# A change to a kernel

A Trainium2 kernel in raw Bass. Each change is traced through the code before it is run; then its result is given, and at the end why.

## The inputs

From the reference program:

~~~python
kernel_name = 'mk_decoder_postln_d2_seqx_r8_577a51'
~~~

The reference program's inputs, by name, type and shape:

~~~text
x: float32 [8, 256, 128]
ctx_1024: float32 [8, 512, 128]
L0_attn_ln_att_g: float32 [128]
L0_attn_ln_att_b: float32 [128]
L0_attn_ln_ffn_g: float32 [128]
L0_attn_ln_ffn_b: float32 [128]
L0_attn_att_time_decay: float32 [128]
L0_attn_att_time_first: float32 [128]
L0_attn_att_mix_k: float32 [128]
L0_attn_att_mix_v: float32 [128]
L0_attn_att_mix_r: float32 [128]
L0_attn_att_wk: float32 [128, 128]
L0_attn_att_wv: float32 [128, 128]
L0_attn_att_wr: float32 [128, 128]
L0_attn_att_wo: float32 [128, 128]
L0_attn_ffn_mix_k: float32 [128]
L0_attn_ffn_mix_r: float32 [128]
L0_attn_ffn_wk: float32 [128, 512]
L0_attn_ffn_wv: float32 [512, 128]
L0_attn_ffn_wr: float32 [128, 128]
L0_xattn_q_w: float32 [128, 128]
L0_xattn_k_w: float32 [128, 128]
L0_xattn_norm_w: float32 [128]
L0_xattn_gate_w: float32 [128, 128]
L0_xattn_gate_b: float32 [128]
L0_ffn_Wr: float32 [8, 128]
L0_ffn_W1: float32 [8, 128, 512]
L0_ffn_b1: float32 [8, 512]
L0_ffn_Wo: float32 [512, 128]
L0_ffn_bo: float32 [128]
L0_ffn_gamma: float32 [128]
L0_ffn_beta: float32 [128]
L1_attn_W_attn: float32 [128, 384]
L1_attn_b_attn: float32 [384]
L1_attn_W_proj: float32 [128, 128]
L1_attn_b_proj: float32 [128]
L1_xattn_Wq: float32 [1024, 128]
L1_xattn_bq: float32 [1024]
L1_xattn_Wk: float32 [1024, 128]
L1_xattn_bk: float32 [1024]
L1_xattn_Wv: float32 [1024, 128]
L1_xattn_bv: float32 [1024]
L1_xattn_Wo: float32 [128, 1024]
L1_ffn_Wr: float32 [128, 8]
L1_ffn_br: float32 [8]
L1_ffn_W1: float32 [8, 128, 512]
L1_ffn_b1: float32 [8, 512]
L1_ffn_W2: float32 [8, 512, 128]
L1_ffn_b2: float32 [8, 128]
~~~

## The kernel

This version passes the check below. Parts that the changes do not touch are left out, as marked.

~~~python
from contextlib import ExitStack
import concourse.bass as bass
from concourse import mybir
F32 = mybir.dt.float32
BF16 = mybir.dt.bfloat16
U32 = mybir.dt.uint32
ALU = mybir.AluOpType
ACT = mybir.ActivationFunctionType
AX = mybir.AxisListType
P = 128
D = 128
BATCH, SEQ, CTX = 8, 256, 512
GROUP = 2
ITERS = BATCH // GROUP
TOK = GROUP * SEQ
# ... lines 16 to 19 left out
LIN = 512
HT = LIN // P
E = 8
# ... lines 23 to 25 left out
XH, DK = 16, 64
PAIRS = XH // 2
CAP = max(1, int(SEQ / E * 1.25))
# ... lines 29 to 31 left out
R_LNG, R_LNB, R_FLNG, R_FLNB, R_DECAY, R_FIRST, R_MK, R_MV, R_MR, R_FMK, R_FMR, R_NORMW = range(12)
R_BATT = 12
R_BQ = 14
R_BK = R_BQ + PAIRS
R_BV = R_BK + PAIRS
R_B1 = R_BV + PAIRS
R_B2 = R_B1 + E * HT
N_COL = R_B2 + E
# ... lines 40 to 52 left out
):
    with ExitStack() as stack:
        def sb(name, shape, dt=F32):
            return stack.enter_context(nc.sbuf_tensor(name, shape, dt))
        def semaphore(name):
            return stack.enter_context(nc.semaphore(name))
        wk, wv, wr, wo = (sb(n, [P, D]) for n in ("wk", "wv", "wr", "wo"))
        fwk = sb("fwk", [P, LIN])
        fwv = sb("fwv", [P, HT, D])
        fwr = sb("fwr", [P, D])
# ... lines 63 to 77 left out
        cols = sb("cols", [P, N_COL])
        decay_w = sb("decay_w", [P, 1])
# ... lines 80 to 84 left out
        ident = sb("ident", [P, P])
# ... lines 86 to 88 left out
        before = sb("before", [P, P], BF16)
# ... lines 90 to 97 left out
        neg_half = sb("neg_half", [P, TT])
        eps_ln = sb("eps_ln", [P, TT])
        eps_rms = sb("eps_rms", [P, TT])
        eps_post = sb("eps_post", [P, TT])
        arena = sb("arena", [P, 17 * TOK])
        class Carve:
            def __init__(self):
                self.at = 0
            def __call__(self, *shape, parts=P):
                n = 1
                for k in shape:
                    n *= k
                view = arena[0:parts, self.at:self.at + n]
                self.at += n
                assert self.at <= 17 * TOK
                if len(shape) == 2:
                    return view.rearrange("p (a b) -> p a b", b=shape[1])
# ... lines 115 to 121 stand in the diff
        pick_f = setup(E, P, parts=E)
        X0 = sb("X0", [P, TT, D])
        X1 = sb("X1", [P, TT, D])
        X = sb("X", [P, TT, D])
        Y = sb("Y", [P, TT, D])
        NHAT = sb("NHAT", [P, TT, D])
# ... lines 128 to 131 left out
        mv = sb("mv", [P, TT, 2])
# ... lines 133 to 145 stand in the diff
        junk = sb("junk", [P, D])
        ssq = sb("ssq", [P, TT])
        nT = sb("nT", [P, TOK])
        nTok = sb("nTok", [P, TT, D])
        qpT = sb("qpT", [P, TOK])
        alpha = sb("alpha", [P, TT, D])
# ... lines 152 to 164 left out
        qT, kT = sb("qT", [P, TOK]), sb("kT", [P, TOK])
        V = sb("V", [P, TT, D])
# ... lines 167 to 174 left out
        O = sb("O", [P, TT, D])
        OT = sb("OT", [P, TOK])
# ... lines 177 to 189 left out
        disp = mix_c(TT, SLOTS)
# ... lines 191 to 200 stand in the diff
        def tiles(i):
            return ps[:, i, :].rearrange("p (t d) -> p t d", t=TT)
        def seqs(i):
            return ps[:, i, :].rearrange("p (b s) -> p b s", b=GROUP)
# ... lines 205 to 207 left out
        wT_ps = semaphore("wT_ps")
# ... lines 209 to 222 stand in the diff
        xT_ps, xT_ready = semaphore("xT_ps"), semaphore("xT_ready")
# ... lines 224 to 242 left out
        q_ready, k_ready = semaphore("q_ready"), semaphore("k_ready")
# ... lines 244 to 248 left out
        r1_ps, e1_arg, e1_exp = semaphore("r1_ps"), semaphore("e1_arg"), semaphore("e1_exp")
# ... lines 250 to 256 stand in the diff
            return v.rearrange("(a n) -> a n", a=1)
# ... lines 258 to 288 left out
        def col(i):
            return cols[:, i:i + 1]
# ... lines 291 to 300 left out
        out_v = out.rearrange("(i b) (t p) d -> i p (b t) d", b=GROUP, p=P)
        ctx_v = ctx_in.rearrange("(i b) (t p) d -> i p (b t) d", b=GROUP, p=P)
        def at(view, it):
            if isinstance(it, int):
                return view[it, :, :, :]
            return view[bass.ds(it, 1), :, :, :].squeeze(0)
        block = stack.enter_context(nc.Block())
        @block.sync
        def _(sp):
            def load_x(it):
                sp.dma_start(X0[:, :, :], at(x_v, it)).then_inc(x_loaded, 16)
            def load_ctx(it):
# ... lines 313 to 319 stand in the diff
            load_ctx(0)
            with sp.Fori(0, ITERS - 1) as it:
                sp.wait_ge(layer_done, it * LAYERS + 1)
                load_x(it + 1)
                sp.wait_ge(av_ps, it + 1)
# ... lines 325 to 327 left out
            sp.wait_ge(out_stored, 16 * ITERS + 1)
        @block.tensor
        def _(pe):
            def turn(src, b):
                for t in range(TT):
                    last = pe.transpose(ps[:, b, t * P:(t + 1) * P], src[:, t, :], ident[:, :])
                return last
            def turn_x(it, n, layers):
                pe.wait_ge(layer_done, it * LAYERS + layers)
                turn(X, 0).then_inc(xT_ps, 1)
                pe.wait_ge(xT_ready, it * 5 + n)
            def token_major(b, lhs, w, row=None):
                for t in range(TT):
                    o = ps[:, b, t * D:(t + 1) * D]
                    if row is not None:
                        pe.matmul(o, ones[0:1, :], row, start=True, stop=False)
                    last = pe.matmul(o, lhs[:, t * P:(t + 1) * P], w, start=row is None, stop=True)
                return last
# ... lines 346 to 354 left out
            for i in range(4):
# ... lines 356 to 360 left out
                else:
                    last = pe.matmul(o, ones[0:1, :], row_of((V_GAMMA, V_BETA, V_NORMW)[i - 1]),
# ... lines 363 to 391 stand in the diff
                for g in range(2):
                    for i in range(4):
                        last = pe.transpose(ps[:, 6 + g, i * P:(i + 1) * P], ctx[:, 4 * g + i, :], ident[:, :])
                    last.then_inc(ctxT_ps, 1)
                turn_x(it, 1, 1)
                token_major(2, XT, gwT[:, :], row_of(V_GATEB)).then_inc(gate_ps, 1)
                pe.wait_ge(nhat_ready, it + 1)
                turn(NHAT, 1).then_inc(nT_ps, 1)
                pe.wait_ge(nT_ready, it + 1)
                pe.matmul(bank(3), qk_fold[:, :], nT[:, :], start=True, stop=True).then_inc(qp_ps, 1)
# ... lines 402 to 538 left out
            def cross_attention(it):
# ... lines 540 to 627 left out
                with pe.Fori(0, PAIRS // 2 - 1) as jj:
                    pair(2 * jj + 1, 1)
                    pair(2 * jj + 2, 0)
# ... lines 631 to 643 stand in the diff
                    if t % QT:
# ... lines 645 to 650 stand in the diff
                        t = b * QT + tq
                        last = pe.matmul(ps[:, 3 + b, 0:SLOTS], X[:, t, :], disp[:, t, :], start=(tq == 0),
                                         stop=(tq == QT - 1))
                    last.then_inc(xb_ps, 1)
                pe.wait_ge(comb_ready, it + 1)
# ... lines 656 to 668 stand in the diff
                    last.then_inc(hid_ps, 1)
                def down(e):
                    pe.wait_ge(hid_ready, it * E + e + 1)
# ... lines 672 to 678 left out
                for e in range(E):
                    if e + 1 < E:
# ... lines 681 to 691 stand in the diff
                        pe.wait_ge(ysl_ready, it * GROUP + t // QT + 1)
                    for k in range(SB):
                        n = min(P, SLOTS - k * P)
# ... lines 695 to 707 stand in the diff
                return act.activation(dst, src, ACT.Copy)
# ... lines 709 to 712 left out
            for n, (src, dst) in enumerate(copies):
                act.wait_ge(wT_ps, n + 1)
                copy(dst, src).then_inc(wT_sb, 1)
            act.wait_ge(wT_sb, N_SETUP)
            act.activation(decay_e[:, :], col(R_DECAY), ACT.Exp).then_inc(cols_ready, 1)
            act.wait_ge(cols_ready, 5)
# ... lines 719 to 742 stand in the diff
# ... lines 743 to 747 left out
                for g in range(2):
                    act.wait_ge(ctxT_ps, it * 2 + g + 1)
                    copy(ctxT[:, g * 512:(g + 1) * 512], bank(6 + g)).then_inc(ctxT_ready, 1)
                x_turned(it, 1)
                act.wait_ge(nT_ps, it + 1)
                act.activation(nT[:, :], bank(1), ACT.Identity, scale=col(R_NORMW)).then_inc(nT_ready, 1)
                act.wait_ge(gate_ps, it + 1)
                act.activation(alpha[:, :, :], tiles(2), ACT.Sigmoid).then_inc(alpha_ready, 1)
                act.wait_ge(qp_ps, it + 1)
                act.activation(qpT[:, :], bank(3), ACT.Copy, scale=float(D) ** -0.5).then_inc(qp_ready, 1)
# ... lines 758 to 779 left out
            def sparse_attention(it):
# ... lines 781 to 791 left out
                def exps(hh, u):
                    act.wait_ge(s_max, it * NH + 2 * hh + u + 1)
                    for t in range(TT):
                        c = (t % QT) * KW
                        last = act.activation(SP_[:, u, t, :], ps[:, 2 * u + t // QT, c:c + KW], ACT.Exp,
                                              bias=snm[:, u, t:t + 1], accum_out=srs[:, u, t:t + 1])
# ... lines 798 to 812 left out
            def cross_attention(it):
                x_turned(it, 4)
                def queries(j, u, b):
                    act.wait_ge(q_ps, it * PAIRS + j + 1)
                    act.wait_ge(cols_ready, 5)
                    act.activation(QTs[:, u, :], bank(b), ACT.Identity, bias=bq_scaled[:, bass.ds(j, 1)],
                                   scale=float(DK) ** -0.5).then_inc(q_ready, 1)
                def keys(j, u, b, seq):
# ... lines 821 to 823 left out
                    act.activation(KTs[:, u, seq * CTX:(seq + 1) * CTX], bank(b), ACT.Identity,
                                   bias=cols[:, bass.ds(R_BK + j, 1)]).then_inc(k_ready, 1)
# ... lines 826 to 834 left out
                def pair(j, u, first=False, more=True):
                    for s in range(NS):
# ... lines 837 to 840 left out
                        if s % 2:
                            act.wait_ge(cT_ps, it * (NS * PAIRS) + j * NS + s + 1)
                            copy(cprobT[:, 1, :], bank(3)).then_inc(cT_odd, 1)
# ... lines 844 to 856 left out
                with act.Fori(0, PAIRS // 2 - 1) as jj:
                    pair(2 * jj + 1, 1)
# ... lines 859 to 900 stand in the diff
# ... lines 901 to 926 left out
            for dst, src in ((ident_bf, ident), (causal, causal_f), (before, before_f), (iota_e, iota_ei),
                             (iota_c, iota_ci)):
                pool.tensor_copy(dst[:, :], src[:, :])
# ... lines 930 to 940 stand in the diff
                pool.tensor_copy(wk_s[:, :], xwT[:, 1, bass.ds(j, 1), :])
# ... lines 942 to 958 stand in the diff
                pool.tensor_tensor(rstd[:, :], vare[:, :], neg_half[:, :], ALU.pow).then_inc(rms_ready, 1)
                pool.wait_ge(nhat_ready, it + 1)
# ... lines 961 to 990 stand in the diff
                dve.drain()
                for z, r in rows_of:
# ... lines 993 to 995 left out
                    last.then_inc(mix_ready, 1)
            dve.memset(hT[:, :, 0:1], 0.0).then_inc(out_stored, 1)
            dve.memset(o_max[:, :, 0:1], -1e38).then_inc(so_ready, 1)
            dve.memset(p_num[:, :, 0:1], 0.0).then_inc(so_ready, 1)
# ... lines 1000 to 1002 left out
            dve.tensor_scalar(decay_w[:, :], decay_e[:, :], -1.0, None, ALU.mult).then_inc(cols_ready, 1)
            dve.tensor_scalar(bq_scaled[:, :], cols[:, R_BQ:R_BQ + PAIRS], float(DK) ** -0.5, None, ALU.mult)\
                .then_inc(cols_ready, 1)
            dve.tensor_scalar(battq_scaled[:, :], col(R_BATT), float(HD) ** -0.5, None, ALU.mult)\
                .then_inc(cols_ready, 1)
# ... lines 1008 to 1071 stand in the diff
                    last = dve.tensor_scalar(NHAT[:, t, :], X[:, t, :], rstd[:, t:t + 1], None, ALU.mult)
# ... lines 1073 to 1078 left out
                dve.wait_ge(lg_exp, it * TT + TT)
# ... lines 1080 to 1085 stand in the diff
                dve.drain()
                dve.wait_ge(alpha_ready, it + 1)
                dve.tensor_tensor(Y[:, :, :], Y[:, :, :], alpha[:, :, :], ALU.mult)
                dve.drain()
# ... lines 1090 to 1096 stand in the diff
                dve.drain()
# ... lines 1098 to 1109 left out
                for e in range(E):
                    dve.wait_ge(pick_ps, it * E + e + 1)
                    dve.tensor_tensor(XE[:, e % 2, :], XT[:, :], bank(3 + e % 2), ALU.mult).then_inc(xe_ready, 1)
# ... lines 1113 to 1119 stand in the diff
                dve.tensor_tensor(X1[:, 0, :], X[:, 0, :], beta_bc[:, :], ALU.add)
                for t in range(1, TT):
                    dve.tensor_tensor(X1[:, t, :], X[:, t, :], beta_bc[:, :], ALU.add)
# ... lines 1123 to 1129 stand in the diff
                        .then_inc(qm_ready, 1)
                def row_max(hh, u):
                    dve.wait_ge(s_ps, it * NH + 2 * hh + u + 1)
                    dve.tensor_reduce(snm[:, u, :].rearrange("p (b t) -> p b t", b=GROUP),
                                      ps[:, 2 * u:2 * u + 2, 0:QT * KW].rearrange("p b (t k) -> p b t k", t=QT),
                                      AX.X, ALU.max, negate=True).then_inc(s_max, 1)
# ... lines 1136 to 1169 left out
                two_heads(NH // 2 - 1, False, False)
# ... lines 1171 to 1177 stand in the diff
                    dve.tensor_copy(Vx[u][:, seq * KT:(seq + 1) * KT, :], tiles(b)).then_inc(vx_ready, 1)
# ... lines 1179 to 1182 left out
                def turned(j, s):
                    dve.wait_ge(cT_ps, it * (NS * PAIRS) + j * NS + s + 1)
                    dve.tensor_copy(cprobT[:, 0, :], bank(2)).then_inc(cT_even, 1)
# ... lines 1186 to 1192 left out
                def add_projected(j, b):
                    dve.wait_ge(wo_ps, it * PAIRS + j + 1)
                    dve.tensor_tensor(X1[:, :, :], X1[:, :, :], tiles(b), ALU.add).then_inc(wo_added, 1)
# ... lines 1196 to 1215 left out
                dve.tensor_copy(X1[:, :, :], X[:, :, :]).then_inc(wo_added, 1)
# ... lines 1217 to 1224 left out
                pair(PAIRS - 1, 1, more=False)
# ... lines 1226 to 1233 stand in the diff
                for t in range(TT):
# ... lines 1235 to 1251 left out
                dve.tensor_reduce(esum[:, :], ex1[:, :, :], AX.X, ALU.add)
                dve.drain()
# ... lines 1254 to 1259 stand in the diff
                dve.drain()
# ... lines 1261 to 1268 left out
                dve.drain()
# ... lines 1270 to 1294 stand in the diff
    'L0_attn_att_mix_r', 'L0_attn_att_wk', 'L0_attn_att_wv', 'L0_attn_att_wr', 'L0_attn_att_wo',
# ... lines 1296 to 1317 left out
~~~

## The check

Each version is built for the chip and then run in the instruction-level simulator with its race detector on. The run must end, and the outputs must be finite and agree with the reference within bounds. A version can fail by a data race, a semaphore race, a deadlock, NaN or inf, wrong values, a read of memory that it has not written, or a refusal by the build. The simulator fills memory that was never written with NaN and refuses most reads of bytes that still belong to an earlier tile.

## Change 1, to the kernel above

~~~diff
--- before.py
+++ after.py
@@ -115,7 +115,7 @@
                 if len(shape) == 3:
                     return view.rearrange("p (a b c) -> p a b c", b=shape[1], c=shape[2])
                 return view
-        setup, rec_c, att_c, sparse_c, cross_c, mix_c = (Carve() for _ in range(6))
+        setup, att_c, sparse_c, cross_c, mix_c = (Carve() for _ in range(5))
         xw_raw = setup(4, PAIRS, D)
         causal_f, before_f = setup(P), setup(P)
         sparse_f = setup(QT, KW)
@@ -133,13 +133,8 @@
         vare = sb("vare", [P, TT])
         rstd = sb("rstd", [P, TT])
         hT = sb("hT", [P, GROUP, SEQ + 1])
-        dT = rec_c(GROUP, SEQ)
-        zk, zv, zr, kS, vS, rS = (rec_c(GROUP, SEQ) for _ in range(6))
         o_max, p_num, q_den = (sb(n, [P, GROUP, SEQ + 1]) for n in ("o_max", "p_num", "q_den"))
-        o_new = rec_c(GROUP, SEQ)
         w_bc = sb("w_bc", [P, SEQ])
-        ex = rec_c(4, GROUP, SEQ)
-        b2v, bv_, t_num, t_den, rec = (rec_c(GROUP, SEQ) for _ in range(5))
         big = sb("big", [P, HT, TOK])
         big2 = sb("big2", [P, HT, TOK])
         rf = sb("rf", [P, TT, D])
@@ -191,10 +186,18 @@
         comb = mix_c(TT, SLOTS)
         combT = mix_c(SB, TOK)
         xb = mix_c(GROUP, SLOTS)
-        hpre = mix_c(2, HT, GROUP * CAP)
         hid = mix_c(2, HT, GROUP * CAP)
         yT = mix_c(GROUP, SLOTS)
         ySl = mix_c(GROUP, SB, D)
+        def by_seq(view):
+            return view.rearrange("p (b s) -> p b s", b=GROUP)
+        def flat(view):
+            return view[:, :, :].rearrange("p t d -> p (t d)")
+        zk, zv, zr = by_seq(qT[:, :]), by_seq(kT[:, :]), by_seq(qpT[:, :])
+        dT, kS, vS = by_seq(OT[:, :]), by_seq(nT[:, :]), by_seq(flat(V))
+        rE, o_new, rec = by_seq(flat(O)), by_seq(flat(nTok)), by_seq(flat(alpha))
+        ex = [by_seq(big[:, i, :]) for i in range(4)]
+        b2v, bv_, t_num, t_den = (by_seq(big2[:, i, :]) for i in range(4))
         ps = stack.enter_context(nc.psum_tensor("ps", [P, 8, 512], F32))
         def bank(i):
             return ps[:, i, :]
@@ -209,14 +212,16 @@
         wT_sb = semaphore("wT_sb")
         cols_ready = semaphore("cols_ready")
         x_loaded, ctx_loaded, out_stored = (semaphore(n) for n in ("x_loaded", "ctx_loaded", "out_stored"))
-        LNS = 9
+        RNS, LNS = 3, 6
+        rvar_ready, rrstd_ready = semaphore("rvar_ready"), semaphore("rrstd_ready")
         var_ready, rstd_ready = semaphore("var_ready"), semaphore("rstd_ready")
+        p_ready, tnum_ready = semaphore("p_ready"), semaphore("tnum_ready")
         xhat_ready, hT_ps, hT_ready = semaphore("xhat_ready"), semaphore("hT_ps"), semaphore("hT_ready")
         mix_ready, kvr_ps, kvr_ready = semaphore("mix_ready"), semaphore("kvr_ps"), semaphore("kvr_ready")
         wkv_arg, wkv_exp = semaphore("wkv_arg"), semaphore("wkv_exp")
         b2v_ready, bv_ready, wkv_ready = semaphore("b2v_ready"), semaphore("bv_ready"), semaphore("wkv_ready")
         att_ps = semaphore("att_ps")
-        kf_ps, kf_relu, kf_ready = semaphore("kf_ps"), semaphore("kf_relu"), semaphore("kf_ready")
+        kf_ps, kf_ready = semaphore("kf_ps"), semaphore("kf_ready")
         rf_ps, rf_ready, ffn_ps = semaphore("rf_ps"), semaphore("rf_ready"), semaphore("ffn_ps")
         LAYERS = 6
         layer_done = semaphore("layer_done")
@@ -250,7 +255,7 @@
         two_hot, pos_ps, disp_ready = semaphore("two_hot"), semaphore("pos_ps"), semaphore("disp_ready")
         comb_ready, combT_ps, combT_ready = semaphore("comb_ready"), semaphore("combT_ps"), semaphore("combT_ready")
         xb_ps, xb_ready = semaphore("xb_ps"), semaphore("xb_ready")
-        hid_ps, hid_biased, hid_ready = (semaphore(n) for n in ("hid_ps", "hid_biased", "hid_ready"))
+        hid_ps, hid_ready = semaphore("hid_ps"), semaphore("hid_ready")
         y_ps, y_ready = semaphore("y_ps"), semaphore("y_ready")
         ysl_ps, ysl_ready, comb_ps = semaphore("ysl_ps"), semaphore("ysl_ready"), semaphore("comb_ps")
         def one_row(v):
@@ -313,7 +318,7 @@
                 sp.dma_start(ctx[:, :, :], at(ctx_v, it)).then_inc(ctx_loaded, 16)
             def store(it):
                 sp.wait_ge(layer_done, it * LAYERS + LAYERS)
-                sp.dma_start(at(out_v, it), X[:, :, :]).then_inc(out_stored, 16)
+                sp.dma_start(at(out_v, it), Y[:, :, :]).then_inc(out_stored, 16)
             load_x(0)
             for dst, src in loads:
                 sp.dma_start(dst, src).then_inc(weights_loaded, 16)
@@ -363,29 +368,38 @@
                                      start=True, stop=True)
                 last.then_inc(wT_ps, 1)
             pe.wait_ge(wT_sb, N_SETUP)
-            def recurrent(it):
-                pe.wait_ge(xhat_ready, it * 2 + 1)
-                turn(NHAT, 0).then_inc(hT_ps, 1)
-                for i, (z, w) in enumerate(((zk, wk), (zv, wv), (zr, wr))):
-                    pe.wait_ge(mix_ready, it * 5 + i + 1)
-                    pe.matmul(bank(1 + i), w[:, :], z[:, :, :], start=True, stop=True).then_inc(kvr_ps, 1)
-                pe.wait_ge(wkv_ready, it + 1)
-                y = rec[:, :, :].rearrange("p b s -> p (b s)")
-                token_major(4, y, wo[:, :]).then_inc(att_ps, 1)
-                pe.wait_ge(xhat_ready, it * 2 + 2)
-                turn(NHAT, 0).then_inc(hT_ps, 1)
-                pe.wait_ge(mix_ready, it * 5 + 4)
-                for h, b in enumerate((1, 2, 3, 5)):
+            def rec_turn(n, k):
+                pe.wait_ge(xhat_ready, n * 2 + k)
+                turn(NHAT, 5).then_inc(hT_ps, 1)
+            def rec_project(n):
+                for i, (z, w, b) in enumerate(((zk, wk, 6), (zv, wv, 7), (zr, wr, 5))):
+                    pe.wait_ge(mix_ready, n * 5 + i + 1)
+                    pe.matmul(bank(b), w[:, :], z[:, :, :], start=True, stop=True).then_inc(kvr_ps, 1)
+            def rec_attend(n):
+                pe.wait_ge(wkv_ready, n + 1)
+                token_major(6, rec[:, :, :].rearrange("p b s -> p (b s)"), wo[:, :]).then_inc(att_ps, 1)
+            def rec_feed(n):
+                pe.wait_ge(mix_ready, n * 5 + 4)
+                for h, b in enumerate((6, 7, 5, 6)):
+                    if h == 3:
+                        pe.wait_ge(kf_ready, n * HT + 1)
                     pe.matmul(bank(b), fwk[:, h * P:(h + 1) * P], zk[:, :, :], start=True, stop=True)\
                         .then_inc(kf_ps, 1)
-                pe.wait_ge(mix_ready, it * 5 + 5)
-                token_major(6, zr[:, :, :].rearrange("p b s -> p (b s)"), fwr[:, :]).then_inc(rf_ps, 1)
-                pe.wait_ge(kf_ready, it * HT + HT)
+                pe.wait_ge(mix_ready, n * 5 + 5)
+                pe.wait_ge(kf_ready, n * HT + 2)
+                token_major(7, zr[:, :, :].rearrange("p b s -> p (b s)"), fwr[:, :]).then_inc(rf_ps, 1)
+                pe.wait_ge(kf_ready, n * HT + HT)
                 for t in range(TT):
                     for h in range(HT):
-                        last = pe.matmul(ps[:, 7, t * D:(t + 1) * D], big2[:, h, t * P:(t + 1) * P],
+                        last = pe.matmul(ps[:, 5, t * D:(t + 1) * D], big2[:, h, t * P:(t + 1) * P],
                                          fwv[:, h, :], start=(h == 0), stop=(h == HT - 1))
                 last.then_inc(ffn_ps, 1)
+            def recurrent(n):
+                rec_turn(n, 1)
+                rec_project(n)
+                rec_attend(n)
+                rec_turn(n, 2)
+                rec_feed(n)
             def memory(it):
                 pe.wait_ge(layer_done, it * LAYERS + 1)
                 pe.wait_ge(ctx_loaded, it * 16 + 16)
@@ -631,13 +645,15 @@
                 pair(PAIRS - 1, 1, more=False)
                 turn_context(PAIRS - 1)
                 project_out(PAIRS - 1, 7)
-            def mixture_top2(it):
+            def mixture_top2(it, more=True):
                 turn_x(it, 5, 5)
                 for t in range(TT):
                     o = ps[:, 1, t * E:(t + 1) * E]
                     pe.matmul(o, ones[0:1, :], rows[0:1, V_BR:V_BR + E], start=True, stop=False)
                     last = pe.matmul(o, XT[:, t * P:(t + 1) * P], wr1[:, :], start=False, stop=True)
                 last.then_inc(r1_ps, 1)
+                if more:
+                    rec_turn(it + 1, 1)
                 pe.wait_ge(two_hot, it + 1)
                 for t in range(TT):
                     o = ps[:, 2, t * E:(t + 1) * E]
@@ -645,6 +661,8 @@
                         pe.matmul(o, ones_bf[:, :], A_bf[:, t - 1, :], start=True, stop=False)
                     last = pe.matmul(o, before[:, :], A_bf[:, t, :], start=(t % QT == 0), stop=True)
                 last.then_inc(pos_ps, 1)
+                if more:
+                    rec_project(it + 1)
                 pe.wait_ge(disp_ready, it + 1)
                 for b in range(GROUP):
                     for tq in range(QT):
@@ -656,13 +674,12 @@
                 for t in range(TT):
                     for k in range(SB):
                         n = min(P, SLOTS - k * P)
-                        last = pe.transpose(ps[0:n, 5 + k, t * P:(t + 1) * P], comb[:, t, k * P:k * P + n], ident[:, :])
+                        last = pe.transpose(ps[0:n, k, t * P:(t + 1) * P], comb[:, t, k * P:k * P + n], ident[:, :])
                 last.then_inc(combT_ps, 1)
                 pe.wait_ge(xb_ready, it * GROUP + GROUP)
+                pe.wait_ge(combT_ready, it + 1)
                 W = GROUP * CAP
                 def up(e):
-                    if e >= 2:
-                        pe.wait_ge(hid_biased, it * E + e - 1)
                     for h in range(HT):
                         last = pe.matmul(ps[:, e % 2, h * W:(h + 1) * W], w1b[:, e, h * P:(h + 1) * P],
                                          xb[:, :, e * CAP:(e + 1) * CAP], start=True, stop=True)
@@ -681,11 +698,10 @@
                         up(e + 1)
                     down(e)
                 pe.wait_ge(y_ready, it * E + E)
-                pe.wait_ge(combT_ready, it + 1)
                 for b in range(GROUP):
                     for k in range(SB):
                         n = min(P, SLOTS - k * P)
-                        last = pe.transpose(ps[0:n, 5 + b, k * D:(k + 1) * D], yT[:, b, k * P:k * P + n], ident[:, :])
+                        last = pe.transpose(ps[0:n, b, k * D:(k + 1) * D], yT[:, b, k * P:k * P + n], ident[:, :])
                     last.then_inc(ysl_ps, 1)
                 for t in range(TT):
                     if t % QT == 0:
@@ -695,13 +711,20 @@
                         last = pe.matmul(ps[:, 4, t * D:(t + 1) * D], combT[0:n, k, t * P:(t + 1) * P],
                                          ySl[0:n, t // QT, k, :], start=(k == 0), stop=(k == SB - 1))
                 last.then_inc(comb_ps, 1)
-            with pe.Fori(0, ITERS) as it:
-                recurrent(it)
+                if more:
+                    rec_attend(it + 1)
+                    rec_turn(it + 1, 2)
+                    rec_feed(it + 1)
+            def group(it, more=True):
                 memory(it)
                 mixture_top1(it)
                 sparse_attention(it)
                 cross_attention(it)
-                mixture_top2(it)
+                mixture_top2(it, more)
+            recurrent(0)
+            with pe.Fori(0, ITERS - 1) as it:
+                group(it)
+            group(ITERS - 1, more=False)
         @block.scalar
         def _(act):
             def copy(dst, src):
@@ -719,24 +742,28 @@
             def x_turned(it, n):
                 act.wait_ge(xT_ps, it * 5 + n)
                 copy(XT[:, :], bank(0)).then_inc(xT_ready, 1)
-            def recurrent(it):
-                act.wait_ge(hT_ps, it * 2 + 1)
-                act.activation(hT[:, :, 1:SEQ + 1], seqs(0), ACT.Identity, bias=col(R_LNB), scale=col(R_LNG))\
+            def rec_turned(n, k, scale, shift):
+                act.wait_ge(hT_ps, n * 2 + k)
+                act.activation(hT[:, :, 1:SEQ + 1], seqs(5), ACT.Identity, bias=col(shift), scale=col(scale))\
                     .then_inc(hT_ready, 1)
-                for i, (dst, f) in enumerate(((kS, ACT.Copy), (vS, ACT.Copy), (rS, ACT.Sigmoid))):
-                    act.wait_ge(kvr_ps, it * 3 + i + 1)
-                    act.activation(dst[:, :, :], seqs(1 + i), f).then_inc(kvr_ready, 1)
+            def rec_projected(n):
+                for i, (dst, f, b, scale) in enumerate(((kS, ACT.Copy, 6, 1.0), (vS, ACT.Copy, 7, 1.0),
+                                                        (rE, ACT.Exp, 5, -1.0))):
+                    act.wait_ge(kvr_ps, n * 3 + i + 1)
+                    act.activation(dst[:, :, :], seqs(b), f, scale=scale).then_inc(kvr_ready, 1)
+            def rec_exp(n, i):
+                act.wait_ge(wkv_arg, n * 4 + i + 1)
+                act.activation(ex[i][:, :, :], ex[i][:, :, :], ACT.Exp).then_inc(wkv_exp, 1)
+            def rec_gate(n):
+                act.wait_ge(rf_ps, n + 1)
+                act.activation(rf[:, :, :], tiles(7), ACT.Sigmoid).then_inc(rf_ready, 1)
+            def recurrent(n):
+                rec_turned(n, 1, R_LNG, R_LNB)
+                rec_projected(n)
                 for i in range(4):
-                    act.wait_ge(wkv_arg, it * 4 + i + 1)
-                    act.activation(ex[:, i, :, :], ex[:, i, :, :], ACT.Exp).then_inc(wkv_exp, 1)
-                act.wait_ge(hT_ps, it * 2 + 2)
-                act.activation(hT[:, :, 1:SEQ + 1], seqs(0), ACT.Identity, bias=col(R_FLNB), scale=col(R_FLNG))\
-                    .then_inc(hT_ready, 1)
-                for h, b in enumerate((1, 2, 3, 5)):
-                    act.wait_ge(kf_ps, it * HT + h + 1)
-                    act.activation(big[:, h, :], bank(b), ACT.Relu).then_inc(kf_relu, 1)
-                act.wait_ge(rf_ps, it + 1)
-                act.activation(rf[:, :, :], tiles(6), ACT.Sigmoid).then_inc(rf_ready, 1)
+                    rec_exp(n, i)
+                rec_turned(n, 2, R_FLNG, R_FLNB)
+                rec_gate(n)
             def memory(it):
                 act.wait_ge(layer_done, it * LAYERS + 1)
                 for t in range(TT):
@@ -859,42 +886,58 @@
                     pair(2 * jj + 2, 0)
                 pair(PAIRS - 1, 1, more=False)
                 context(PAIRS - 1)
-            def mixture_top2(it):
+            def mixture_top2(it, more=True):
                 x_turned(it, 5)
+                if more:
+                    rec_turned(it + 1, 1, R_LNG, R_LNB)
                 act.wait_ge(e1_arg, it + 1)
                 act.activation(ex1[:, :, :], ex1[:, :, :], ACT.Exp).then_inc(e1_exp, 1)
+                if more:
+                    rec_projected(it + 1)
                 for b in range(GROUP):
                     act.wait_ge(xb_ps, it * GROUP + b + 1)
                     copy(xb[:, b, :], ps[:, 3 + b, 0:SLOTS]).then_inc(xb_ready, 1)
                 act.wait_ge(combT_ps, it + 1)
                 for k in range(SB):
                     n = min(P, SLOTS - k * P)
-                    last = copy(combT[0:n, k, :], ps[0:n, 5 + k, :])
+                    last = copy(combT[0:n, k, :], ps[0:n, k, :])
                 last.then_inc(combT_ready, 1)
+                W = GROUP * CAP
                 def relu(e):
-                    act.wait_ge(hid_biased, it * E + e + 1)
-                    act.activation(hid[:, e % 2, :, :], hpre[:, e % 2, :, :], ACT.Relu).then_inc(hid_ready, 1)
+                    act.wait_ge(hid_ps, it * E + e + 1)
+                    for h in range(HT):
+                        last = act.activation(hid[:, e % 2, h, :], ps[:, e % 2, h * W:(h + 1) * W], ACT.Relu,
+                                              bias=col(R_B1 + e * HT + h))
+                    last.then_inc(hid_ready, 1)
                 relu(0)
                 for e in range(E):
                     if e + 1 < E:
                         relu(e + 1)
+                    if more and e < 4:
+                        rec_exp(it + 1, e)
                     act.wait_ge(y_ps, it * E + e + 1)
                     act.activation(yT[:, :, e * CAP:(e + 1) * CAP],
-                                   ps[:, 2 + e % 2, 0:GROUP * CAP].rearrange("p (b c) -> p b c", b=GROUP),
+                                   ps[:, 2 + e % 2, 0:W].rearrange("p (b c) -> p b c", b=GROUP),
                                    ACT.Identity, bias=col(R_B2 + e)).then_inc(y_ready, 1)
                 for b in range(GROUP):
                     act.wait_ge(ysl_ps, it * GROUP + b + 1)
                     for k in range(SB):
                         n = min(P, SLOTS - k * P)
-                        last = copy(ySl[0:n, b, k, :], ps[0:n, 5 + b, k * D:(k + 1) * D])
+                        last = copy(ySl[0:n, b, k, :], ps[0:n, b, k * D:(k + 1) * D])
                     last.then_inc(ysl_ready, 1)
-            with act.Fori(0, ITERS) as it:
-                recurrent(it)
+                if more:
+                    rec_turned(it + 1, 2, R_FLNG, R_FLNB)
+                    rec_gate(it + 1)
+            def group(it, more=True):
                 memory(it)
                 mixture_top1(it)
                 sparse_attention(it)
                 cross_attention(it)
-                mixture_top2(it)
+                mixture_top2(it, more)
+            recurrent(0)
+            with act.Fori(0, ITERS - 1) as it:
+                group(it)
+            group(ITERS - 1, more=False)
         @block.gpsimd
         def _(pool):
             pool.memset(ident[:, :], 0.0)
@@ -930,11 +973,25 @@
             pool.tensor_copy(pick[:, :, :], pick_f[:, :, :])
             pool.tensor_copy(sparse[:, :], sparse_f[:, :, :].rearrange("p a b -> p (a b)"))
             pool.drain().then_inc(consts_ready, 1)
-            def rstd_of(it, n, var, eps):
+            def rstd_of(it, n, eps):
                 pool.wait_ge(var_ready, it * LNS + n)
-                pool.tensor_tensor(vare[:, :], var, eps[:, :], ALU.add)
+                pool.tensor_tensor(vare[:, :], variance, eps[:, :], ALU.add)
                 pool.drain()
                 pool.tensor_tensor(rstd[:, :], vare[:, :], neg_half[:, :], ALU.pow).then_inc(rstd_ready, 1)
+            def rec_rstd(n, k):
+                pool.wait_ge(rvar_ready, n * RNS + k)
+                pool.tensor_tensor(vare[:, :], variance, eps_ln[:, :], ALU.add)
+                pool.drain()
+                pool.tensor_tensor(rstd[:, :], vare[:, :], neg_half[:, :], ALU.pow).then_inc(rrstd_ready, 1)
+            def rec_numerator(n):
+                pool.wait_ge(wkv_exp, n * 4 + 2)
+                pool.tensor_tensor(b2v[:, :, :], ex[1][:, :, :], vS[:, :, :], ALU.mult).then_inc(b2v_ready, 1)
+                pool.wait_ge(wkv_exp, n * 4 + 4)
+                pool.tensor_tensor(bv_[:, :, :], ex[3][:, :, :], vS[:, :, :], ALU.mult)
+                pool.wait_ge(p_ready, n + 1)
+                pool.tensor_tensor(t_num[:, :, :], ex[2][:, :, :], p_num[:, :, 0:SEQ], ALU.mult)
+                pool.drain()
+                pool.tensor_tensor(t_num[:, :, :], t_num[:, :, :], bv_[:, :, :], ALU.add).then_inc(tnum_ready, 1)
             variance = mv[:, :, 1:2].rearrange("p t o -> p (t o)")
             def stage(it, j):
                 pool.tensor_copy(wq_s[:, :], xwT[:, 0, bass.ds(j, 1), :])
@@ -942,17 +999,7 @@
                 pool.drain().then_inc(staged, 1)
             pool.wait_ge(wT_sb, N_SETUP)
             pool.wait_ge(cols_ready, 5)
-            with pool.Fori(0, ITERS) as it:
-                rstd_of(it, 1, variance, eps_ln)
-                pool.wait_ge(wkv_exp, it * 4 + 2)
-                pool.tensor_tensor(b2v[:, :, :], ex[:, 1, :, :], vS[:, :, :], ALU.mult).then_inc(b2v_ready, 1)
-                pool.wait_ge(wkv_exp, it * 4 + 4)
-                pool.tensor_tensor(bv_[:, :, :], ex[:, 3, :, :], vS[:, :, :], ALU.mult).then_inc(bv_ready, 1)
-                rstd_of(it, 2, variance, eps_ln)
-                for h in range(HT):
-                    pool.wait_ge(kf_relu, it * HT + h + 1)
-                    pool.tensor_tensor(big2[:, h, :], big[:, h, :], big[:, h, :], ALU.mult).then_inc(kf_ready, 1)
-                rstd_of(it, 3, variance, eps_ln)
+            def group(it, more=True):
                 pool.wait_ge(ssq_ready, it + 1)
                 pool.tensor_tensor(vare[:, :], ssq[:, :], eps_rms[:, :], ALU.add)
                 pool.drain()
@@ -961,30 +1008,51 @@
                 for t in range(TT):
                     last = pool.tensor_tensor(nTok[:, t, :], NHAT[:, t, :], normw_bc[:, :], ALU.mult)
                 last.then_inc(ntok_ready, 1)
-                rstd_of(it, 4, variance, eps_ln)
-                rstd_of(it, 5, variance, eps_post)
-                rstd_of(it, 6, variance, eps_ln)
+                rstd_of(it, 1, eps_ln)
+                rstd_of(it, 2, eps_post)
+                rstd_of(it, 3, eps_ln)
                 stage(it, 0)
-                rstd_of(it, 7, variance, eps_ln)
+                rstd_of(it, 4, eps_ln)
                 with pool.Fori(0, PAIRS - 1) as j:
                     pool.wait_ge(k_ps, it * (2 * PAIRS) + 2 * j + 2)
                     stage(it, j + 1)
-                rstd_of(it, 8, variance, eps_ln)
-                rstd_of(it, 9, variance, eps_ln)
+                rstd_of(it, 5, eps_ln)
+                if more:
+                    rec_rstd(it + 1, 1)
+                    rec_numerator(it + 1)
+                    rec_rstd(it + 1, 2)
+                rstd_of(it, 6, eps_ln)
+                if more:
+                    rec_rstd(it + 1, 3)
+            rec_rstd(0, 1)
+            rec_numerator(0)
+            rec_rstd(0, 2)
+            rec_rstd(0, 3)
+            with pool.Fori(0, ITERS - 1) as it:
+                group(it)
+            group(ITERS - 1, more=False)
         @block.vector
         def _(dve):
-            def layer_norm(it, n, src, dst):
+            def moments(src):
                 for t in range(TT):
                     dve.bn_stats(bn[:, t, :], src[:, t, :])
                 dve.drain()
                 for t in range(TT):
                     last = dve.bn_aggr(mv[:, t, :], bn[:, t, :])
-                last.then_inc(var_ready, 1)
-                dve.wait_ge(rstd_ready, it * LNS + n)
+                return last
+            def normalised(src, dst):
                 for t in range(TT):
                     last = dve.tensor_scalar(dst[:, t, :], src[:, t, :], mv[:, t, 0:1], rstd[:, t:t + 1],
                                              ALU.subtract, ALU.mult)
                 return last
+            def layer_norm(it, n, src, dst):
+                moments(src).then_inc(var_ready, 1)
+                dve.wait_ge(rstd_ready, it * LNS + n)
+                return normalised(src, dst)
+            def rec_norm(n, k, src, dst):
+                moments(src).then_inc(rvar_ready, 1)
+                dve.wait_ge(rrstd_ready, n * RNS + k)
+                return normalised(src, dst)
             def token_shift(rows_of):
                 now, prev = hT[:, :, 1:SEQ + 1], hT[:, :, 0:SEQ]
                 dve.tensor_tensor(dT[:, :, :], now, prev, ALU.subtract)
@@ -1008,64 +1076,81 @@
             dve.drain()
             dve.tensor_scalar(w_bc[:, :], w_bc[:, :], decay_w[:, 0:1], None, ALU.add).then_inc(cols_ready, 1)
             dve.drain()
-            def recurrent(it):
-                dve.wait_ge(x_loaded, it * 16 + 16)
-                layer_norm(it, 1, X0, NHAT).then_inc(xhat_ready, 1)
-                dve.wait_ge(hT_ready, it * 2 + 1)
+            def rec_first_norm(n):
+                dve.wait_ge(x_loaded, n * 16 + 16)
+                rec_norm(n, 1, X0, NHAT).then_inc(xhat_ready, 1)
+            def rec_shift(n):
+                dve.wait_ge(hT_ready, n * 2 + 1)
                 token_shift(((zk, R_MK), (zv, R_MV), (zr, R_MR)))
-                dve.wait_ge(kvr_ready, it * 3 + 1)
+            def rec_exponents(n):
+                dve.wait_ge(kvr_ready, n * 3 + 1)
                 for b in range(GROUP):
                     dve.tensor_tensor_scan(o_max[:, b, 1:SEQ + 1], w_bc[:, :], kS[:, b, :], -1e38, ALU.add, ALU.max)
                 dve.drain()
                 for b in range(GROUP):
-                    last = dve.scalar_tensor_tensor(out=ex[:, 0, b, :], in0=o_max[:, b, 0:SEQ], scalar=decay_w[:, 0:1],
+                    last = dve.scalar_tensor_tensor(out=ex[0][:, b, :], in0=o_max[:, b, 0:SEQ], scalar=decay_w[:, 0:1],
                                                     in1=o_max[:, b, 1:SEQ + 1], op0=ALU.add, op1=ALU.subtract)
                 last.then_inc(wkv_arg, 1)
-                dve.tensor_tensor(ex[:, 1, :, :], kS[:, :, :], o_max[:, :, 1:SEQ + 1], ALU.subtract)\
+                dve.tensor_tensor(ex[1][:, :, :], kS[:, :, :], o_max[:, :, 1:SEQ + 1], ALU.subtract)\
                     .then_inc(wkv_arg, 1)
                 for b in range(GROUP):
                     dve.scalar_tensor_tensor(out=o_new[:, b, :], in0=kS[:, b, :], scalar=col(R_FIRST),
                                              in1=o_max[:, b, 0:SEQ], op0=ALU.add, op1=ALU.max)
                 dve.drain()
-                dve.tensor_tensor(ex[:, 2, :, :], o_max[:, :, 0:SEQ], o_new[:, :, :], ALU.subtract)\
+                dve.tensor_tensor(ex[2][:, :, :], o_max[:, :, 0:SEQ], o_new[:, :, :], ALU.subtract)\
                     .then_inc(wkv_arg, 1)
-                dve.scalar_tensor_tensor(out=ex[:, 3, :, :], in0=kS[:, :, :], scalar=col(R_FIRST), in1=o_new[:, :, :],
+                dve.scalar_tensor_tensor(out=ex[3][:, :, :], in0=kS[:, :, :], scalar=col(R_FIRST), in1=o_new[:, :, :],
                                          op0=ALU.add, op1=ALU.subtract).then_inc(wkv_arg, 1)
-                dve.wait_ge(wkv_exp, it * 4 + 2)
+            def rec_wkv(n):
+                dve.wait_ge(wkv_exp, n * 4 + 2)
                 for b in range(GROUP):
-                    dve.tensor_tensor_scan(q_den[:, b, 1:SEQ + 1], ex[:, 0, b, :], ex[:, 1, b, :], 0.0, ALU.mult, ALU.add)
-                dve.wait_ge(b2v_ready, it + 1)
+                    dve.tensor_tensor_scan(q_den[:, b, 1:SEQ + 1], ex[0][:, b, :], ex[1][:, b, :], 0.0, ALU.mult, ALU.add)
+                dve.wait_ge(b2v_ready, n + 1)
                 for b in range(GROUP):
-                    dve.tensor_tensor_scan(p_num[:, b, 1:SEQ + 1], ex[:, 0, b, :], b2v[:, b, :], 0.0, ALU.mult, ALU.add)
-                dve.drain()
-                dve.wait_ge(wkv_exp, it * 4 + 4)
-                dve.tensor_tensor(t_den[:, :, :], ex[:, 2, :, :], q_den[:, :, 0:SEQ], ALU.mult)
-                dve.tensor_tensor(t_num[:, :, :], ex[:, 2, :, :], p_num[:, :, 0:SEQ], ALU.mult)
-                dve.drain()
-                dve.tensor_tensor(t_den[:, :, :], t_den[:, :, :], ex[:, 3, :, :], ALU.add)
-                dve.wait_ge(bv_ready, it + 1)
-                dve.tensor_tensor(t_num[:, :, :], t_num[:, :, :], bv_[:, :, :], ALU.add)
+                    last = dve.tensor_tensor_scan(p_num[:, b, 1:SEQ + 1], ex[0][:, b, :], b2v[:, b, :], 0.0,
+                                                  ALU.mult, ALU.add)
+                last.then_inc(p_ready, 1)
+                dve.drain()
+                dve.wait_ge(wkv_exp, n * 4 + 4)
+                dve.tensor_tensor(t_den[:, :, :], ex[2][:, :, :], q_den[:, :, 0:SEQ], ALU.mult)
+                dve.drain()
+                dve.tensor_tensor(t_den[:, :, :], t_den[:, :, :], ex[3][:, :, :], ALU.add)
+                dve.drain()
+                dve.wait_ge(kvr_ready, n * 3 + 3)
+                dve.scalar_tensor_tensor(out=t_den[:, :, :], in0=rE[:, :, :], scalar=1.0, in1=t_den[:, :, :],
+                                         op0=ALU.add, op1=ALU.mult)
                 dve.drain()
                 dve.reciprocal(rec[:, :, :], t_den[:, :, :])
-                dve.wait_ge(kvr_ready, it * 3 + 3)
-                dve.tensor_tensor(t_num[:, :, :], t_num[:, :, :], rS[:, :, :], ALU.mult)
-                dve.drain()
+                dve.drain()
+                dve.wait_ge(tnum_ready, n + 1)
                 dve.tensor_tensor(rec[:, :, :], rec[:, :, :], t_num[:, :, :], ALU.mult).then_inc(wkv_ready, 1)
-                dve.wait_ge(att_ps, it + 1)
-                dve.tensor_tensor(X1[:, :, :], X0[:, :, :], tiles(4), ALU.add)
-                dve.drain()
-                layer_norm(it, 2, X1, NHAT).then_inc(xhat_ready, 1)
-                dve.wait_ge(hT_ready, it * 2 + 2)
+            def rec_second_norm(n):
+                dve.wait_ge(att_ps, n + 1)
+                dve.tensor_tensor(X1[:, :, :], X0[:, :, :], tiles(6), ALU.add)
+                dve.drain()
+                rec_norm(n, 2, X1, NHAT).then_inc(xhat_ready, 1)
+            def rec_feed(n):
+                dve.wait_ge(hT_ready, n * 2 + 2)
                 token_shift(((zk, R_FMK), (zr, R_FMR)))
-                dve.wait_ge(rf_ready, it + 1)
-                dve.wait_ge(ffn_ps, it + 1)
-                dve.tensor_tensor(Y[:, :, :], rf[:, :, :], tiles(7), ALU.mult)
+                for h, b in enumerate((6, 7, 5, 6)):
+                    dve.wait_ge(kf_ps, n * HT + h + 1)
+                    dve.scalar_tensor_tensor(out=big2[:, h, :], in0=bank(b), scalar=0.0, in1=bank(b),
+                                             op0=ALU.max, op1=ALU.mult).then_inc(kf_ready, 1)
                 dve.tensor_tensor(X1[:, :, :], X1[:, :, :], X0[:, :, :], ALU.add)
-                dve.drain()
-                dve.tensor_tensor(Y[:, :, :], Y[:, :, :], X1[:, :, :], ALU.add)
-                dve.drain()
-                dve.wait_ge(out_stored, it * 16 + 1)
-                layer_norm(it, 3, Y, X).then_inc(layer_done, 1)
+                dve.wait_ge(rf_ready, n + 1)
+                dve.wait_ge(ffn_ps, n + 1)
+                dve.tensor_tensor(rf[:, :, :], rf[:, :, :], tiles(5), ALU.mult)
+                dve.drain()
+                dve.tensor_tensor(rf[:, :, :], rf[:, :, :], X1[:, :, :], ALU.add)
+                dve.drain()
+                rec_norm(n, 3, rf, X).then_inc(layer_done, 1)
+            def recurrent(n):
+                rec_first_norm(n)
+                rec_shift(n)
+                rec_exponents(n)
+                rec_wkv(n)
+                rec_second_norm(n)
+                rec_feed(n)
             def memory(it):
                 dve.wait_ge(rms_ready, it + 1)
                 for t in range(TT):
@@ -1080,6 +1165,7 @@
                 dve.reciprocal(rinv[:, 0:TT], rsum[:, 0, 0:TT])
                 dve.drain()
                 dve.wait_ge(av_ps, it + 1)
+                dve.wait_ge(out_stored, it * 16 + 1)
                 for t in range(TT):
                     dve.scalar_tensor_tensor(out=Y[:, t, :], in0=ps[:, 6, t * D:(t + 1) * D], scalar=rinv[:, t:t + 1],
                                              in1=X[:, t, :], op0=ALU.mult, op1=ALU.subtract)
@@ -1090,7 +1176,7 @@
                 dve.scalar_tensor_tensor(out=Y[:, :, :], in0=X[:, :, :], scalar=2.0, in1=Y[:, :, :],
                                          op0=ALU.mult, op1=ALU.add)
                 dve.drain()
-                layer_norm(it, 4, Y, X).then_inc(layer_done, 1)
+                layer_norm(it, 1, Y, X).then_inc(layer_done, 1)
             def mixture_top1(it):
                 dve.wait_ge(route_ps, it + 1)
                 dve.tensor_copy(lg[:, :, :], ps[:, 1, 0:TT * E].rearrange("p (t e) -> p t e", t=TT))
@@ -1113,7 +1199,7 @@
                 dve.wait_ge(moe_ps, it + 1)
                 dve.tensor_tensor(Y[:, :, :], X[:, :, :], tiles(1), ALU.add)
                 dve.drain()
-                layer_norm(it, 5, Y, Y)
+                layer_norm(it, 2, Y, Y)
                 dve.drain()
                 for t in range(TT):
                     dve.tensor_tensor(Y[:, t, :], Y[:, t, :], gamma_bc[:, :], ALU.mult)
@@ -1123,7 +1209,7 @@
                 dve.drain()
                 dve.tensor_tensor(Y[:, :, :], Y[:, :, :], X1[:, :, :], ALU.add)
                 dve.drain()
-                layer_norm(it, 6, Y, X).then_inc(layer_done, 1)
+                layer_norm(it, 3, Y, X).then_inc(layer_done, 1)
             def sparse_attention(it):
                 def mask_head(hh, u):
                     dve.tensor_scalar(qm[:, u, :], qT[:, :], head_mask[:, bass.ds(2 * hh + u, 1)], None, ALU.mult)\
@@ -1171,7 +1257,7 @@
                 dve.wait_ge(proj_ps, it + 1)
                 dve.tensor_tensor(Y[:, :, :], X[:, :, :], tiles(1), ALU.add)
                 dve.drain()
-                layer_norm(it, 7, Y, X).then_inc(layer_done, 1)
+                layer_norm(it, 4, Y, X).then_inc(layer_done, 1)
             def cross_attention(it):
                 def context_values(j, u, b, seq):
                     dve.wait_ge(vx_ps, it * (2 * PAIRS) + 2 * j + seq + 1)
@@ -1226,8 +1312,10 @@
                 normalise(PAIRS - 1, 1)
                 add_projected(PAIRS - 1, 7)
                 dve.drain()
-                layer_norm(it, 8, X1, X).then_inc(layer_done, 1)
-            def mixture_top2(it):
+                layer_norm(it, 5, X1, X).then_inc(layer_done, 1)
+            def mixture_top2(it, more=True):
+                if more:
+                    rec_first_norm(it + 1)
                 dve.wait_ge(r1_ps, it + 1)
                 dve.tensor_copy(lg[:, :, :], ps[:, 1, 0:TT * E].rearrange("p (t e) -> p t e", t=TT))
                 dve.drain()
@@ -1254,6 +1342,8 @@
                 dve.reciprocal(einv[:, :], esum[:, :])
                 dve.drain()
                 dve.tensor_tensor(ex1[:, :, :], ex1[:, :, :], einv[:, :].unsqueeze(2).to_broadcast([P, TT, E]), ALU.mult)
+                if more:
+                    rec_shift(it + 1)
                 dve.wait_ge(pos_ps, it + 1)
                 dve.scalar_tensor_tensor(out=posA[:, :, :], in0=ps[:, 2, 0:TT * E].rearrange("p (t e) -> p t e", t=TT),
                                          scalar=1.0, in1=A[:, :, :], op0=ALU.add, op1=ALU.mult)
@@ -1270,25 +1360,26 @@
                 for t in range(TT):
                     last = dve.tensor_tensor(slots(comb, t), slots(disp, t), per_expert(ex1, t), ALU.mult)
                 last.then_inc(comb_ready, 1)
-                W = GROUP * CAP
-                for e in range(E):
-                    dve.wait_ge(hid_ps, it * E + e + 1)
-                    if e >= 2:
-                        dve.wait_ge(hid_ready, it * E + e - 1)
-                    dve.tensor_tensor(hpre[:, e % 2, :, :], ps[:, e % 2, 0:HT * W].rearrange("p (h w) -> p h w", h=HT),
-                                      cols[:, R_B1 + e * HT:R_B1 + (e + 1) * HT].unsqueeze(2).to_broadcast([P, HT, W]),
-                                      ALU.add).then_inc(hid_biased, 1)
+                if more:
+                    rec_exponents(it + 1)
+                    rec_wkv(it + 1)
+                    rec_second_norm(it + 1)
                 dve.wait_ge(comb_ps, it + 1)
                 dve.tensor_tensor(Y[:, :, :], X[:, :, :], tiles(4), ALU.add)
                 dve.drain()
-                layer_norm(it, 9, Y, X).then_inc(layer_done, 1)
-            with dve.Fori(0, ITERS) as it:
-                recurrent(it)
+                layer_norm(it, 6, Y, Y).then_inc(layer_done, 1)
+                if more:
+                    rec_feed(it + 1)
+            def group(it, more=True):
                 memory(it)
                 mixture_top1(it)
                 sparse_attention(it)
                 cross_attention(it)
-                mixture_top2(it)
+                mixture_top2(it, more)
+            recurrent(0)
+            with dve.Fori(0, ITERS - 1) as it:
+                group(it)
+            group(ITERS - 1, more=False)
 _INS = [
     'x', 'ctx_1024', 'L0_attn_ln_att_g', 'L0_attn_ln_att_b', 'L0_attn_ln_ffn_g', 'L0_attn_ln_ffn_b',
     'L0_attn_att_time_decay', 'L0_attn_att_time_first', 'L0_attn_att_mix_k', 'L0_attn_att_mix_v',
~~~

### Trace

1. Hunks in order.
 - The `rec_c` carve goes. `zk, zv, zr, dT, kS, vS, rE, o_new, rec, ex, b2v, bv_, t_num, t_den` become views of `qT, kT, qpT, OT, nT, V, O, nTok, alpha, big, big2`. `hpre` goes.
 - Semaphores `rvar_ready, rrstd_ready, p_ready, tnum_ready` arrive; `kf_relu, hid_biased` go; `LNS` falls to 6 and `RNS` is 3.
 - The store reads `Y`.
 - PE: recurrent work moves to banks 5, 6, 7 and for `it + 1` is woven into `mixture_top2`; combT and ySl transposes move to banks 0 upward.
 - ACT: `rE` by `ACT.Exp`, ReLU with bias straight from PSUM, exps woven into the expert loop.
 - Pool: `rec_rstd`, `rec_numerator`; squaring leaves.
 - DVE: the split recurrent parts, `1 + rE` folded into the denominator, squared ReLU from PSUM, `rf` in place of `Y`.

2. Layer counts. `recurrent(0)` gives `layer_done` 1. Group 0 gives 2 to 6, the sixth from `layer_norm(it, 6, Y, Y)`, and `rec_feed(1)` then gives 7. Group 1's `it * LAYERS + 1` is 7; the last trip it=3 needs 19, supplied by `rec_feed(3)` in group 2. The counts meet.

3. Does the store race with the next write of `Y`? SP waits `it * LAYERS + LAYERS`, then reads `Y`. The recurrent tail writes `rf` and `X`, not `Y`. The printed first write of `Y` in `memory` follows `dve.wait_ge(out_stored, it * 16 + 1)`: 1 for it=0 (the memset), 17 for it=1, 49 for it=3. That wait closes it.

4. `X0`: `load_x(it + 1)` waits `it * LAYERS + 1`, which follows the add of `X0` in `rec_feed(it)`. `rec_first_norm(1)` waits `x_loaded` 32. SP reaches that load before `store(0)`, so no cycle arises there.

5. Shared `mv`, `vare`, `rstd`. DVE order in the tail is norm 5, rec 1, rec 2, norm 6, rec 3. Pool order is `rstd_of` 5, `rec_rstd` 1, `rec_numerator`, `rec_rstd` 2, `rstd_of` 6, `rec_rstd` 3. The orders match, and DVE waits for each rstd before its next moments. For n=1, `rvar_ready` needs 4, 5, 6 after the three of n=0.

6. Tail banks. SLOTS = 8 * 40 = 320, so SB = 3 and combT uses banks 0, 1, 2. Bank 0 was drained into `XT`, bank 1 was read before routing, and bank 2 before `disp_ready`. PE then waits `combT_ready` before `up(0)`, closing banks 0 and 1 and, for `down`, bank 2; `xb_ready` closes 3 and 4. ySl in banks 0 and 1 follows `y_ready` of 8, hence all ReLUs.

7. The removed `hid_biased` wait: can `up(2)` overwrite bank 0 under `relu(0)`? PE issues `up(0)`, `up(1)`, `down(0)`, `up(2)`. `down(0)` waits `hid_ready` for e=0, incremented on the last of four ACT reads of that bank. For `hid`, `relu(2)` comes after ACT's `y_ps` wait for e=0, so `down(0)` has read it. At e=6 the same order covers `up(7)`. Closed.

8. Recurrent banks. `rec_turn` writes 5 and ACT reads it before `mix_ready`; projections use 6, 7, 5. Attention output returns to 6 after `wkv_ready`. In the feed, h = 0, 1, 2, 3 use 6, 7, 5, 6, with `kf_ready` 1 before the reuse of 6, 2 before `rf` in 7, and 4 before the ffn output in 5. Each wait is incremented by the DVE instruction that read the bank. No bank collision remains.

9. Aliases. `zk` to `rec` live on attention buffers whose printed uses precede `layer_done` 5 and resume after `layer_done` 1 of the next group. `ex` is read by Pool and DVE; Pool's last read precedes `tnum_ready`, which DVE awaits before its last write of `rec`. `b2v`, `bv_`, `t_num`, `t_den` are `big2` 0 to 3; `rec_feed` overwrites them after `wkv_ready`. The left-out lines of `mixture_top1` may use `big`; nothing printed shows a conflict.

10. Cross-engine cycle? ACT's woven `rec_exp` waits `wkv_arg`, from DVE after `kvr_ready`, from ACT's earlier `rec_projected`. PE supplies `kvr_ps` before its `disp_ready` wait, and DVE did `rec_shift` before `pos_ps`. DVE's `att_ps` wait is met by PE after `comb_ps`, which does not need DVE's later work. PE's feed wait follows DVE's norm 6. No cycle.

11. Algebra. `rec = t_num / ((1 + exp(-r)) * t_den)` equals the sigmoid gate. DVE waits `kvr_ready` n*3+3 for `rE`, and drains separate the chained writes. Pool's `t_num` waits `p_ready` and `wkv_exp` n*4+4, with a drain before the add.

12. Operand legality. Pool's new operands are all SBUF. ACT's bias columns are `R_B1 + e * HT + h`, one per partition. DVE has: `dve.scalar_tensor_tensor(out=big2[:, h, :], in0=bank(b), scalar=0.0, in1=bank(b), op0=ALU.max, op1=ALU.mult)`. Is that pair permitted? Both tensor inputs are PSUM bank b. The Trainium skill, on the PSUM page, says a VectorE instruction may take at most one tensor input from PSUM; given two, trn2 reads the second as zeros and reports no error. The exemptions are pointer scalars and match-load pairs, neither of which applies.

13. Following it: `max(x, 0) * 0` is 0 for every h, so `big2` is zero on the first trip h=0 as on h=3. The ffn product in bank 5 is then zero, `rf * 0` is zero, and the layer normalises `X1` alone. That is finite but lacks the feed-forward term in every group. The old code read PSUM once into `big` by ACT and squared SBUF data on Pool.

14. Weighing. Ordering, counts, banks and aliases close in the printed lines. The two-PSUM-input instruction is met on every schedule from `recurrent(0)`. By the stated chip behaviour nothing is reported and the values are wrong; a build refusal is the next likeliest form, and a simulator that reads both inputs would let it pass. The forecast is finite, wrong values.

Verdict before the run: it gives wrong values (chance of passing: 36 in 100).

### Result

The version was refused by the build.

~~~text
AssertionError: scalar_tensor_tensor: in0 and in1 cannot both be in PSUM; an instruction reads at most one non-scalar input from PSUM (copy one to SBUF first)
  line 1034, in decoder_kernel: @block.vector
  line 1379, in _: recurrent(0)
  line 1153, in recurrent: rec_feed(n)
  line 1137, in rec_feed: dve.scalar_tensor_tensor(out=big2[:, h, :], in0=bank(b), scalar=0.0, in1=bank(b),
~~~

## Trying a fix

Step 12 found this fault: the refused `scalar_tensor_tensor` at line 1137 has `in0=bank(b)` and `in1=bank(b)`, both PSUM. A repair can read PSUM once and square in SBUF, with `kf_ready` still following `big2`. No other printed DVE instruction repeats the slip.

~~~diff
--- before.py
+++ after.py
@@ -1135,6 +1135,7 @@
                 for h, b in enumerate((6, 7, 5, 6)):
                     dve.wait_ge(kf_ps, n * HT + h + 1)
-                    dve.scalar_tensor_tensor(out=big2[:, h, :], in0=bank(b), scalar=0.0, in1=bank(b),
-                                             op0=ALU.max, op1=ALU.mult).then_inc(kf_ready, 1)
+                    dve.tensor_scalar(big[:, h, :], bank(b), 0.0, None, ALU.max)
+                    dve.drain()
+                    dve.tensor_tensor(big2[:, h, :], big[:, h, :], big[:, h, :], ALU.mult).then_inc(kf_ready, 1)
                 dve.tensor_tensor(X1[:, :, :], X1[:, :, :], X0[:, :, :], ALU.add)
                 dve.wait_ge(rf_ready, n + 1)
~~~

Each instruction now reads at most one PSUM tensor, and the drain orders the square after its input. `big` is free: Pool's last reads of `ex` precede `tnum_ready`, which DVE awaited, and any later user likely starts after `layer_done`. `kf_ready` still counts four and follows the read of the bank. The refusal came while the first `recurrent(0)` was built, so a fault in the woven tail may still be hidden; a pass is likelier. Chance of passing: 77 in 100.

The patched version produced NaN or inf.

~~~text
NonfiniteError: dt.float32@ps_set+2560:[[4096, 128], [1, 512]]_acted has 2 nonfinite elements, 0.0030517578125%
~~~

### A second try, on top of the first

The first fault is gone: the build accepts the split square, and a fault it hid now shows. Offset 2560 is 5 * 512, bank 5, read across 128 partitions and 512 columns; 2 of those 65536 results are nonfinite. Among the printed full-bank activations there, `(rE, ACT.Exp, 5, -1.0)` fits: exp(-r) exceeds the fp32 range once r falls below about -88, while the old `ACT.Sigmoid` stays bounded. The change set this off by folding `1 + rE` into `t_den`; that product can overflow even earlier. That a few r lie so low is likely, though no printed value shows it. A repair must bound the gate at its source and apply it as a factor: `ACT.Sigmoid` into `rE`, multiplied into `rec` after the reciprocal of plain `t_den`.

~~~diff
--- before.py
+++ after.py
@@ -749,5 +749,5 @@
             def rec_projected(n):
                 for i, (dst, f, b, scale) in enumerate(((kS, ACT.Copy, 6, 1.0), (vS, ACT.Copy, 7, 1.0),
-                                                        (rE, ACT.Exp, 5, -1.0))):
+                                                        (rE, ACT.Sigmoid, 5, 1.0))):
                     act.wait_ge(kvr_ps, n * 3 + i + 1)
                     act.activation(dst[:, :, :], seqs(b), f, scale=scale).then_inc(kvr_ready, 1)
@@ -1118,8 +1118,7 @@
                 dve.drain()
                 dve.wait_ge(kvr_ready, n * 3 + 3)
-                dve.scalar_tensor_tensor(out=t_den[:, :, :], in0=rE[:, :, :], scalar=1.0, in1=t_den[:, :, :],
-                                         op0=ALU.add, op1=ALU.mult)
-                dve.drain()
                 dve.reciprocal(rec[:, :, :], t_den[:, :, :])
+                dve.drain()
+                dve.tensor_tensor(rec[:, :, :], rec[:, :, :], rE[:, :, :], ALU.mult)
                 dve.drain()
                 dve.wait_ge(tnum_ready, n + 1)
~~~

Sigmoid lies between 0 and 1, so neither `rE` nor its product with the reciprocal can overflow through the gate. The wait on `kvr_ready` stays before the read of `rE`, drains separate the chained writes of `rec`, and no count moves. The message does not name its instruction, so another reader of bank 5 remains possible, and the woven tail may hide a race. A pass is still likelier. Chance of passing: 80 in 100.

The patched version passed the check.

The pass confirms that both faults are gone and that the trace's counts, banks and aliases held in the check; a chip did not run it. As the second try changed only the gate, the pass bears out that the nonfinite results came from it; the `_acted` in the message places them in the result of `ACT.Exp` itself, before the fold into `t_den`. The two tries together cure both faults. They give up the one-instruction squared ReLU and the gate folded into the denominator. `kf_ready` now follows the square, so the PE's reuse of banks 6 and 7 waits for more than the read of the bank. The two hunks of the second try were not run apart. Its "A repair must bound the gate at its source and apply it as a factor" is too strict: a bound on the argument of `ACT.Exp` would also keep the result finite. That `big` is free for the square rests partly on left-out lines; only the run covers those.

## Why change 1 failed

One rule decides the refusal, and a second decides the failure of the first try. The Trainium skill's PSUM page allows a VectorE instruction at most one tensor input from PSUM; the pointer-scalar exemption does not help, since 0.0 is an immediate and both banks are tensor inputs. Before the change `act.activation(big[:, h, :], bank(b), ACT.Relu)` read the bank once and the square took SBUF data.

The second rule is that an exponential in fp32 needs an argument bounded so that it cannot overflow where a nonfinite result is refused; here the run stopped at the activation's own result, not at a final output. The identity behind `1 + rE` is exact on paper only: an r far below zero makes exp(-r) overflow although the sigmoid is merely near 0. The old `rS` came from `ACT.Sigmoid`. The exponentials in `ex[1]`, `ex[2]` and `ex[3]` are safe, because each argument is a difference from a maximum and cannot be positive.

The build refuses this version, so no program exists and nothing reaches a chip.

The trace in hindsight. Step 12 found the right line and rule. Step 14 went wrong with "a build refusal is the next likeliest form". It carried the skill page's account of execution over to the whole check, which builds each version before it runs it. Both operands are slices of `ps`, visible without any data, so a refusal had to be weighed first, and ahead of "a simulator that reads both inputs".

Step 11 missed the second fault. "equals the sigmoid gate" holds as algebra, but the step did not ask what range `rE` reaches. The first try's run showed nonfinite results, and the patched version passed with `ACT.Sigmoid` in place of `ACT.Exp`. So the forecast of "finite, wrong values" fails twice: the build comes first, and behind it the unpatched gate was not finite.

Step 13 followed zeros through a run that did not take place, and its "That is finite" is false because of the same gate.

To carry over. When a change makes a VectorE instruction read PSUM directly, count its non-scalar PSUM inputs, the same bank twice included; if the count is two, and it is not one of the match-load pairs that the page exempts, expect the builder to refuse it before asking what values it would give. When a change rewrites a bounded function through an exponential, check the range of the argument as well as the algebra.
